# A change to a kernel

A Trainium2 kernel in raw Bass. Each change is traced through the code before it is run; then its result is given, and at the end why.

## The inputs

From the reference program:

~~~python
kernel_name = 'mk_hybrid_d1_jaxref_r8_26ca5f'
~~~

The reference program's inputs, by name, type and shape:

~~~text
L0_attn_a_x: float32 [16, 256, 128]
L0_attn_a_log_A_real: float32 [128, 64]
L0_attn_a_A_imag: float32 [128, 64]
L0_attn_a_C_re: float32 [128, 64]
L0_attn_a_C_im: float32 [128, 64]
L0_attn_a_log_dt: float32 [128]
L0_attn_a_D: float32 [128]
L0_attn_a_ln_w: float32 [128]
L0_attn_a_ln_b: float32 [128]
L0_attn_b_Wqkv: float32 [128, 384]
L0_attn_b_Wout: float32 [128, 128]
L0_ffn_gate_w: float32 [128, 8]
L0_ffn_gate_b: float32 [8]
L0_ffn_w1: float32 [8, 128, 512]
L0_ffn_b1: float32 [8, 512]
L0_ffn_w2: float32 [8, 512, 128]
L0_ffn_b2: float32 [8, 128]
L0_ffn_ws1: float32 [128, 512]
L0_ffn_bs1: float32 [512]
L0_ffn_ws2: float32 [512, 128]
L0_ffn_bs2: float32 [128]
~~~

## The kernel

This version passes the check below. Parts that the changes do not touch are left out, as marked.

~~~python
from contextlib import ExitStack
import numpy as np
import concourse.bass as bass
from concourse import mybir
ALU = mybir.AluOpType
ACT = mybir.ActivationFunctionType
AX = mybir.AxisListType
F32 = mybir.dt.float32
F16 = mybir.dt.float16
BF16 = mybir.dt.bfloat16
I32 = mybir.dt.int32
P = 128
D = 128
NB, SEQ = 16, 256
NT = NB * SEQ // P
TPB = SEQ // P
BANK = 512
# ... lines 18 to 28 left out
NE, HID = 8, 512
NX = NE + 1
MT = HID // P
GT = BANK // P
NG = NT // GT
WS = 1024.0
UN = 8
TS = 2 * P
# ... lines 37 to 39 left out
GRP = 8
NGRP = NT // GRP
ROUTED_IN_ATTENTION = NGRP - 1
STRIDE = NT * P + TS
# ... lines 44 to 46 left out
GH, HG = 4, 4
# ... lines 48 to 51 left out
CT = 8
# ... lines 53 to 88 left out
def front_stage(nc, t):
    with ExitStack() as ctx:
        sem = stage_semaphores(nc, ctx, "c_")
        scratch = t.arena
        at = [0]
        def carve(*shape):
            n = int(np.prod(shape))
            v = scratch[:, at[0]:at[0] + n]
            at[0] += n
            if len(shape) == 2:
                v = v.rearrange("p (a b) -> p a b", b=shape[1])
            if len(shape) == 3:
                v = v.rearrange("p (a b c) -> p a b c", b=shape[1], c=shape[2])
            return v
# ... lines 103 to 130 left out
        ps = t.psum
# ... lines 132 to 158 left out
        up_mm, hidden, split, down_mm, merged, high, primed = (sem(n) for n in (
            "up_mm", "hidden", "split", "down_mm", "merged", "high", "primed"))
# ... lines 161 to 165 left out
        route = route_program(nc, t, sem, scratch[:, early_at + rows_words:])
# ... lines 167 to 175 left out
        def _(sp):
# ... lines 177 to 206 left out
            for r in regs:
                row = sp.snap(r, min_val=0, max_val=NE * STRIDE - TS)
# ... lines 209 to 214 left out
        def _(pool):
# ... lines 216 to 298 left out
        def _(act):
# ... lines 300 to 330 left out
            def normalise(g):
                act.wait_ge(x_nmr, g + 1)
                for i in range(GRP * g, GRP * g + GRP):
                    ins = nc.scalar.activation(XN[:, i, :], t.RES[:, i, :], ACT.Identity,
                                               bias=m_n.nmr[:, i:i + 1], scale=m_n.rstd[:, i:i + 1])
                ins.then_inc(xn_ready, 1)
# ... lines 337 to 347 left out
            def normal(g):
# ... lines 349 to 355 left out
                nc.scalar.activation(t.ROWS[:, s, 0:D], XN[:, s, :], ACT.Copy).then_inc(row_high, 1)
            def gelu(g):
                act.wait_ge(split, g + 1)
# ... lines 359 to 363 left out
                nc.scalar.activation(H16[:, g % 2, 0], HF[:, g % 2], ACT.Copy).then_inc(high, 1)
# ... lines 365 to 368 left out
            for q in range(4):
                act.wait_ge(kdig_mm, q + 1)
                nc.scalar.activation(KDIG[0:LF, :, 32 * q:32 * q + 32],
                                     ps[4 + q][0:LF, :].rearrange("a (h b) -> a b h", b=LF),
                                     ACT.Copy, scale=2.0).then_inc(kdig_sb, 1)
            normalise(1)
            act.wait_ge(klag_mm, 1)
            nc.scalar.activation(KLAG, ps[5][:, 0:SEQ].rearrange("p (t h) -> p t h", h=D), ACT.Copy).then_inc(klag_sb, 1)
# ... lines 377 to 383 left out
            for k in range(2):
                act.wait_ge(halves_mm, k + 1)
                nc.scalar.activation(t.XT[:, k, 0:GRP * P], ps[k].bitcast(F16), ACT.Copy).then_inc(halves, 1)
# ... lines 387 to 400 left out
        def _(pe):
# ... lines 402 to 427 left out
            def down(g):
                pe.wait_ge(split, g + 3)
                pe.wait_ge(merged, g + 1)
                for j in range(GT):
                    out = ps[4 + g % 2][:, D * j:D * j + D]
                    for m in range(MT):
                        js = slice(P * j, P * j + P)
# ... lines 435 to 439 left out
            def gate(g):
                if g == 0:
                    pe.wait_ge(halves, 2)
                else:
                    pe.wait_ge(turned[g], 16 * GRP)
                    route.logits_taken(pe, g - 1)
                    route.ranks_taken(pe, g - 1)
                route.gate(pe, g, ps[7])
# ... lines 448 to 504 left out
        def _(dve):
# ... lines 506 to 600 left out
            dve.sem_inc(split, 2)
# ... lines 602 to 633 left out
            def statistics(g):
                for tt in range(TPB):
                    dve.wait_ge(inv_mm, 2 * g + tt + 1)
                    for b in range(CB):
                        ins = dve.bn_stats(t.STATS[:, 4 * tt + b, :], CONV[2 * g + tt][:, D * b:D * b + D])
                link(ins)
                mg = rows_of(t.NRM, NT + 8 * g, NT + 8 * g + 8)
                norm_statistics(dve, link, t.STATS[:, 0:8, :], mg).then_inc(r_var, 1)
            def offsets(g):
                mg = rows_of(t.NRM, NT + 8 * g, NT + 8 * g + 8)
                dve.wait_ge(r_rstd, g + 1)
                stt(mg.nmr, mg.mean, -1.0, mg.rstd, ALU.mult, ALU.mult).then_inc(r_nmr, 1)
# ... lines 646 to 681 left out
            def split_step(g):
                dve.wait_ge(down_mm, g + 1)
                dve.wait_ge(high, g + 1)
                tt_(H16[:, g % 2, 1], HF[:, g % 2], H16[:, g % 2, 0], ALU.subtract).then_inc(split, 1)
# ... lines 686 to 744 left out
def tile_list(t, dve, link, E8, LISTS, ends_set, listed):
# ... lines 746 to 750 left out
    last = t.BASE[0:1, NGRP, :]
    link(tt(COUNT, last, t.BASE[0:1, 0, :], ALU.subtract))
    dve.tensor_copy(t.ENDS, last).then_inc(ends_set, 1)
# ... lines 754 to 772 left out
def route_program(nc, t, sem, scratch):
# ... lines 774 to 797 left out
    def gate(pe, g, bank):
        for j in range(GRP):
            s = slice(P * (GRP * g + j), P * (GRP * g + j + 1))
            for k, (x, w) in enumerate(((t.XTH, t.GWH), (t.XTL, t.GWH), (t.XTH, t.GWL))):
                ins = pe.matmul(bank[:, NE * j:NE * j + NE], x[:, s], w, start=(k == 0), stop=(k == 2))
        ins.then_inc(gate_mm, 1)
    def logits_taken(pe, g):
        pe.wait_ge(logits_read, g - part.first + 1)
    def rank(pe, g, bank):
        pe.wait_ge(zeroed, 1)
        pe.wait_ge(chosen_set, g - part.first + 1)
        pe.matmul(bank[:, 0:n + NE], t.BEFORE, CHOSEN.rearrange("p t e -> p (t e)"), start=True, stop=False, skip_group_check=True)
        for j in range(GRP):
            ins = pe.matmul(bank[:, NE * (j + 1):n + NE], t.ONES16,
                            CHOSEN[:, j:j + 1, :].broadcast_to([P, GRP - j, NE]),
                            start=False, stop=(j == GRP - 1), skip_group_check=True)
        ins.then_inc(rank_mm, 1)
# ... lines 815 to 830 left out
    def second(dve, g):
# ... lines 832 to 840 left out
    def positions(dve, g, bank):
# ... lines 842 to 845 left out
        dve.tensor_tensor(t.BASE[:, g + 1, :], bank[:, n:n + NE], base, ALU.add).then_inc(ranks_read, 1)
# ... lines 847 to 851 left out
    def dispatch_first(pool, g, tiles=range(GRP)):
        done = g - part.first
        pool.wait_ge(placed, done + 1)
        pool.wait_ge(iotas, 1 + 2 * done)
        for i in range(GRP * g + tiles.start, GRP * g + tiles.stop):
            nc.gpsimd.indirect_dma_start(xs, bass.IndirectOffsetOnAxis(ap=t.PLACE[:, 0, i:i + 1], axis=0),
                                         ROWI[:, i, :], None).then_inc(sent[i % GRP // (GRP // 2)], 16)
    def dispatch_second(pool, g, halves=range(2)):
# ... lines 860 to 872 left out
    def sent_all(pool, last):
        for h in range(2):
            pool.wait_ge(sent[h], 16 * GRP * (last - part.first))
    part.first = 0
    part.clear, part.gate, part.logits_taken, part.rank, part.ranks_taken = clear, gate, logits_taken, rank, ranks_taken
    part.largest, part.second, part.chosen = largest, second, chosen
    part.logits, part.select, part.positions, part.place = logits, select, positions, place
    part.dispatch, part.sent_all = dispatch, sent_all
    part.dispatch_first, part.dispatch_second = dispatch_first, dispatch_second
    return part
def batch_norm_program(nc, t, sem, route, first):
# ... lines 884 to 917 left out
    def turn(sp, c):
        sp.wait_ge(rows_set, c - first + 1)
        if c - first >= 4:
            landed(sp, c - 4)
        for i in range(TPB * c, TPB * c + TPB):
            sp.dma_start_transpose(t.XT[:, :, P * i:P * i + P], t.ROWS[:, i, 0:2 * D]).then_inc(turned[(c - first) % 4], 16)
    def landed(eng, c):
        eng.wait_ge(turned[(c - first) % 4], 16 * TPB * ((c - first) // 4 + 1))
    part.gpsimd, part.scalar, part.turn, part.landed = gpsimd, scalar, turn, landed
    return part
def shared_stage(nc, t, tag, first):
    with ExitStack() as ctx:
        sem = stage_semaphores(nc, ctx, f"x{tag}_")
        up_mm, hidden, split, down_mm, merged, high, primed = (sem(n) for n in (
# ... lines 932 to 940 left out
        at = t.arena[:, 4 * MT * BANK:]
# ... lines 942 to 944 left out
        route = route_program(nc, t, sem, at[:, 6 * NE + SLOTS * (NE + 2):])
        route.first = first
# ... lines 947 to 951 left out
        def _(sp):
# ... lines 953 to 959 left out
            for r in regs:
                row = sp.snap(r, min_val=0, max_val=NE * STRIDE - TS)
# ... lines 962 to 966 left out
        def _(pool):
# ... lines 968 to 977 left out
        def _(pe):
# ... lines 979 to 985 left out
            def down(g):
                pe.wait_ge(split, g + 3)
                pe.wait_ge(merged, g + 1)
                for j in range(GT):
                    out = t.psum[4 + g % 2][:, D * j:D * j + D]
                    for m in range(MT):
                        js = slice(P * j, P * j + P)
# ... lines 993 to 1001 left out
            def gate(g):
                pe.wait_ge(turned[g - first], 16 * len(fresh[g - first]))
                if g > first:
                    route.logits_taken(pe, g - 1)
                route.gate(pe, g, t.psum[6])
            def rank(g):
                if g > first:
                    route.ranks_taken(pe, g - 1)
                route.rank(pe, g, t.psum[7])
# ... lines 1011 to 1018 left out
        def _(act):
            def normal(f, tiles):
# ... lines 1021 to 1027 left out
                nc.scalar.activation(t.ROWS[:, s, 0:D], t.XN[:, s, :], ACT.Copy).then_inc(row_high, 1)
# ... lines 1029 to 1033 left out
            for g in range(NG):
                act.wait_ge(split, g + 1)
# ... lines 1036 to 1040 left out
        def _(dve):
# ... lines 1042 to 1047 left out
            dve.sem_inc(split, 2)
# ... lines 1049 to 1064 left out
            def split_step(g):
# ... lines 1066 to 1069 left out
                dve.tensor_tensor(H16[:, g % 2, 1], HF[:, g % 2], H16[:, g % 2, 0], ALU.subtract).then_inc(split, 1)
# ... lines 1071 to 1093 left out
def routed_program(nc, t, tag, sem, back_at):
    part = Bag()
    at = [0]
# ... lines 1097 to 1114 left out
    at[0] = back_at if back_at is not None else at[0]
    BACK = [carve(F32, 2, CT, D) for _ in range(NT // CT)]
# ... lines 1117 to 1120 left out
    up_mm, hidden, high, split, down_mm, y_set = (sem(n) for n in (
        "up_mm", "hidden", "high", "split", "down_mm", "y_set"))
    back_in, primed = [sem(f"back_in{i}") for i in range(NT // CT)], sem("primed")
    ps = t.psum
# ... lines 1125 to 1127 left out
    def after(eng, s, n):
        if not (isinstance(n, int) and n <= 0):
            eng.wait_ge(s, n)
# ... lines 1131 to 1145 left out
        tiles = xs.bitcast(F16)[:, 0:2 * D].rearrange("(s p) r -> s p r", p=TS)
# ... lines 1147 to 1172 left out
    def tensor(pe):
# ... lines 1174 to 1195 left out
        def body(k, first, last):
            mine = expert_values(pe, k, 0)
            late = expert_values(pe, k, 1)
# ... lines 1199 to 1220 left out
    def vector(dve):
        def take_out(k, i, e):
            n = k * UN + i
            after(dve, down_mm, n + 1)
            after(dve, y_out[i % 4], written(k, i) - 16 * NHALF)
            dve.tensor_tensor(Y[i % 4], ps[6 + i % 2][:, 0:NHALF * D].rearrange("p (h d) -> p h d", d=D),
                              t.B2[:, e, :].rearrange("p (o d) -> p o d", o=1).broadcast_to([P, NHALF, D]), ALU.add).then_inc(y_set, 1)
        def fetch_bias(i, e):
            dve.tensor_copy(BIAS[i % 4], t.B1[:, e, :]).then_inc(bias_set, 1)
        def body(k, first, last):
            ahead = expert_values(dve, k, 2)
            late = expert_values(dve, k, 1)
# ... lines 1233 to 1237 left out
            for i in range(tiles_of(last)):
# ... lines 1239 to 1243 left out
                dve.tensor_tensor(H16[i % 4][:, 1], HF[i % 2], H16[i % 4][:, 0], ALU.subtract).then_inc(split, 1)
# ... lines 1245 to 1264 left out
        ins = dve.scalar_tensor_tensor(res, routed.BACK[c][:, 0, i % CT], t.WEIGHT[:, 0, i:i + 1], res, ALU.mult, ALU.add)
    return ins
def weigh_second(nc, t, routed, c, tiles):
    for i in tiles:
        row = routed.BACK[c][:, 1, i % CT]
        ins = nc.scalar.activation(row, row, ACT.Copy, scale=t.WEIGHT[:, 1, i:i + 1])
    return ins
def last_stage(nc, t, store):
    with ExitStack() as ctx:
# ... lines 1274 to 1280 left out
        def _(sp):
# ... lines 1282 to 1287 left out
        def _(pool):
            routed.gpsimd(pool)
        @block.tensor
        def _(pe):
            routed.tensor(pe)
        @block.scalar
        def _(act):
# ... lines 1295 to 1300 left out
        def _(dve):
# ... lines 1302 to 1311 left out
def middle_program(nc, t, sem, routed):
    first_added, second_weighted, summed = sem("d_first_added"), sem("d_second_weighted"), sem("d_summed")
    link_step, stats_in, rooted, nmr = sem("d_link"), sem("d_stats"), sem("d_rooted"), sem("d_nmr")
    xn_act, xn_dve, turned, high, low = sem("d_xn_act"), sem("d_xn_dve"), sem("d_turned"), sem("d_high"), sem("d_low")
    part = Bag()
    part.low = low
# ... lines 1318 to 1326 left out
    def second(k):
# ... lines 1328 to 1335 left out
    def weigh(act, k):
        act.wait_ge(routed.back_in[chunk(k)], 32)
        weigh_second(nc, t, routed, chunk(k), tiles(k)).then_inc(second_weighted, 1)
    def first(dve, k):
        dve.wait_ge(routed.back_in[chunk(k)], 32)
        weigh_first(dve, t, routed, chunk(k), tiles(k)).then_inc(first_added, 1)
    def add(dve, k):
        dve.wait_ge(first_added, k + 1)
        dve.wait_ge(second_weighted, k + 1)
        dve.tensor_tensor(t.RES[:, rows(k), :], t.RES[:, rows(k), :], second(k), ALU.add).then_inc(summed, 1)
    def statistics(dve, k):
        dve.wait_ge(summed, k + 1)
        for i in tiles(k):
            ins = dve.bn_stats(t.RSTATS[:, i, :], t.RES[:, i, :])
        link_dve(dve, ins)
        norm_statistics(dve, lambda x: link_dve(dve, x), t.RSTATS[:, rows(k), :], numbers(k)).then_inc(stats_in, 1)
# ... lines 1352 to 1355 left out
    def offsets(dve, k):
        m = numbers(k)
        dve.wait_ge(rooted, k + 1)
        dve.scalar_tensor_tensor(m.nmr, m.mean, -1.0, m.rstd, ALU.mult, ALU.mult).then_inc(nmr, 1)
    def normal_dve(dve, k):
        m, first = numbers(k), PIECES[k][0]
# ... lines 1362 to 1367 left out
        m, first = numbers(k), PIECES[k][0]
# ... lines 1369 to 1373 left out
    def bank(q):
        return t.psum[4 + q] if q < 4 else t.psum[1]
    def turn(pe, q):
# ... lines 1377 to 1380 left out
        if q > 4:
            pe.wait_ge(low, q)
# ... lines 1383 to 1385 left out
    def highs(act, q):
        act.wait_ge(turned, q + 1)
        nc.scalar.activation(t.XTH[:, BANK * q:BANK * (q + 1)], bank(q), ACT.Copy).then_inc(high, 1)
    def lows(dve, q):
        dve.wait_ge(high, q + 1)
        s = slice(BANK * q, BANK * (q + 1))
        dve.tensor_tensor(t.XTL[:, s], bank(q), t.XTH[:, s], ALU.subtract).then_inc(low, 1)
    part.weigh, part.first, part.add, part.statistics, part.root = weigh, first, add, statistics, root
    part.offsets, part.normal_dve, part.normal = offsets, normal_dve, normal
    part.turn, part.highs, part.lows = turn, highs, lows
    return part
def attention_stage(nc, t):
    with ExitStack() as ctx:
        sem = stage_semaphores(nc, ctx, "a_")
        routed = routed_program(nc, t, "f", sem, ARENA - BACK_WORDS)
        middle = middle_program(nc, t, sem, routed)
        at = [0]
# ... lines 1403 to 1412 left out
        KST = [carve(F16, HG, SEQ) for _ in range(3)]
        DENSE = [carve(F16, 4, SEQ) for _ in range(2)]
        PR = [carve(F32, 3, BANK) for _ in range(2)]
# ... lines 1416 to 1427 stand in the diff
        XH = t.XTH.rearrange("p (b n) -> p b n", n=SEQ)
# ... lines 1429 to 1434 stand in the diff
            "proj", "v_mm", "highs_set", "parts", "vset", "m_mm", "m_red", "m16", "mt_mm", "mrow_set"))
        dense_out, qk_in = [sem(f"dense_out{i}") for i in range(2)], [sem(f"qk_in{i}") for i in range(3)]
        mrow_in = [sem(f"mrow_in{h}") for h in range(2)]
        (st_mm, exps, av_mm, ot_set, ft_mm, att, fa_mm, att_hi, att_lo, fo_mm, added) = (sem(n) for n in (
            "st_mm", "exps", "av_mm", "ot_set", "ft_mm", "att", "fa_mm", "att_hi", "att_lo", "fo_mm", "added"))
        block = ctx.enter_context(nc.Block())
        def after(eng, s, n):
            if not (isinstance(n, int) and n <= 0):
                eng.wait_ge(s, n)
        assert at[0] + ROUTE_WORDS <= ARENA - BACK_WORDS
# ... lines 1445 to 1456 stand in the diff
        def _(sp):
            for r in range(3):
                sp.dma_start(t.dram["spread"][r][:, 3], t.dram["fixed_rows"]).then_inc(consts_in, 16)
            routed.sync(sp)
            sp.wait_ge(consts_in, 48)
# ... lines 1462 to 1486 stand in the diff
                    load_qk(b + 2)
            body(-2, 0, STAGES[-2])
            pipeline(sp, body)
            for c in range(NB - 5, NB - 1):
                batches.landed(sp, c)
        @block.gpsimd
        def _(pool):
            words = [v.rearrange("p G g n -> p (G g n)").bitcast(F32) for v in QPAD]
            for v in (*words, V32[0], V32[1], IDB, MASKB, MASKT):
# ... lines 1496 to 1501 left out
            nc.gpsimd.affine_select(out=MASKB, in_=MASKB, compare_op=ALU.is_ge, fill=-1.0e30, base=0,
                                    pattern=[[0, GH], [-1, P]], channel_multiplier=1).then_inc(masks, 1)
            nc.gpsimd.affine_select(out=MASKT, in_=MASKT, compare_op=ALU.is_ge, fill=-1.0e30, base=0,
                                    pattern=[[0, GH], [1, P]], channel_multiplier=-1).then_inc(masks, 1)
            routed.gpsimd(pool)
            for k in range(len(PIECES)):
                middle.root(pool, k)
            route.clear(pool)
# ... lines 1510 to 1519 stand in the diff
            def project(c):
                if c < TPB:
                    pe.wait_ge(middle.low, 1)
                for k in range(2):
                    out, ws = ps[0][:, SEQ * k:SEQ * k + SEQ], slice(D * k, D * k + D)
                    for i, (w, x) in enumerate(((t.QKWH, XH), (t.QKWH, XL), (t.QKWL, XH))):
                        ins = pe.matmul(out, w[:, ws], x[:, c, :], start=(i == 0), stop=(i == 2))
                ins.then_inc(proj, 1)
            def values(c):
# ... lines 1529 to 1563 stand in the diff
                    after(pe, mrow_in[G // 2], 64 * b + 64)
                if b == 0 and G == 0:
                    pe.wait_ge(middle.low, 4)
                after(pe, exps, 4 * b + G)
# ... lines 1568 to 1583 stand in the diff
                    early = PR[G % 2][:, g // 2, SEQ * (g % 2):SEQ * (g % 2) + SEQ]
                    late = PR[G % 2][:, 2, P * g:P * g + P]
                    pe.matmul(out, V32[q][:, 0, 4 * G + g, :], early, start=True, stop=False)
                    ins = pe.matmul(out[:, P:2 * P], V32[q][:, 1, 4 * G + g, :], late, start=False, stop=True)
                ins.then_inc(av_mm, 1)
            def turn_back(b, q, tile):
                if tile == 0:
                    after(pe, ot_set, 2 * b + 2)
                    after(pe, added, b)
                else:
                    after(pe, att, 2 * b + 1)
                for G in range(HG):
                    ins = pe.transpose(ps[1][:, P * G:P * G + P], OT[q][:, G, P * tile:P * tile + P], t.ID)
                ins.then_inc(ft_mm, 1)
            def turn_out(b):
                after(pe, att, 2 * b + 2)
                for tile in range(TPB):
                    ins = pe.transpose(ps[1][:, P * tile:P * tile + P], ATT[:, tile, :], t.ID)
                ins.then_inc(fa_mm, 1)
            def project_out(b):
                after(pe, att_lo, b + 1)
                for tile in range(TPB):
                    js, out = slice(P * tile, P * tile + P), slice(SEQ + P * tile, SEQ + P * tile + P)
                    for i, (x, w) in enumerate(((ATH, t.VOWH), (ATL, t.VOWH), (ATH, t.VOWL))):
# ... lines 1608 to 1614 stand in the diff
                    if G == 0 and second:
                        if first:
                            after(pe, parts, b + 2)
                        if gate_group(b - 1) is not None:
# ... lines 1619 to 1669 stand in the diff
            middle.turn(pe, 1)
            pe.wait_ge(cast, 1)
            pipeline(pe, body)
        @block.scalar
        def _(act):
# ... lines 1675 to 1684 left out
            def highs(c):
                after(act, proj, c + 1)
                if c >= 2:
                    act.wait_ge(dense_out[c % 2], 48 * (c // 2))
                nc.scalar.activation(DENSE[c % 2][:, 1:3], ps[0].rearrange("p (k n) -> p k n", n=SEQ), ACT.Copy).then_inc(highs_set, 1)
            def store_qk(c):
                to = t.dram["spread"][c % 3].rearrange("k c d g G n -> c (d g G) k n")
                words = DENSE[c % 2].rearrange("p k n -> p (k n)").bitcast(F32).rearrange("p (k n) -> p k n", k=4)
                if c >= 3:
                    act.wait_ge(qk_in[c % 3], 80 * (c // 3))
                act.wait_ge(parts, c + 1)
                act.dma_start(to[0], words[:, 1:3]).then_inc(dense_out[c % 2], 16)
                act.dma_start(to[1], words[:, 1:4:2]).then_inc(dense_out[c % 2], 16)
# ... lines 1698 to 1711 stand in the diff
                after(act, av_mm, 4 * b + 2 * half + 2)
                nc.scalar.activation(OT[q][:, 2 * half:2 * half + 2, :], ps[4].rearrange("p (g n) -> p g n", n=SEQ),
                                     ACT.Copy).then_inc(ot_set, 1)
            def out_high(b):
# ... lines 1716 to 1722 stand in the diff
                    if G == 2 and first:
# ... lines 1724 to 1739 stand in the diff
                    if b == -1 and G == 3:
                        middle.normal(act, 3)
                    if b == 0:
# ... lines 1743 to 1750 stand in the diff
            middle.weigh(act, 3)
            middle.weigh(act, 4)
# ... lines 1753 to 1755 left out
        def _(dve):
# ... lines 1757 to 1764 left out
            middle.statistics(dve, 1)
            middle.lows(dve, 0)
            middle.first(dve, 2)
            tt, ts, stt = dve.tensor_tensor, dve.tensor_scalar, dve.scalar_tensor_tensor
            def split(c):
# ... lines 1770 to 1789 stand in the diff
            def normalise(b, tile):
                after(dve, ft_mm, 2 * b + tile + 1)
                src = ps[1].rearrange("p (h d) -> p h d", d=32)
                dve.reciprocal(RC[:, tile, :], src[:, :, 8]).then_inc(rc_set, 1)
                dve.wait_ge(rc_set, 2 * b + tile + 1)
                tt(ATT[:, tile, :].rearrange("p (h d) -> p h d", d=8), src[:, :, 0:8],
                   RC[:, tile, :].rearrange("p (h o) -> p h o", o=1).broadcast_to([P, NH, 8]), ALU.mult).then_inc(att, 1)
            def statistics(b):
                after(dve, added, b + 1)
                for tile in range(TPB):
                    ins = dve.bn_stats(t.RSTATS[:, TPB * b + tile, :], t.RES[:, TPB * b + tile, :])
                ins.then_inc(row_stats, 1)
            def out_low(b):
                after(dve, att_hi, b + 1)
                tt(ATL, ps[1][:, 0:SEQ], ATH, ALU.subtract).then_inc(att_lo, 1)
            def add(b):
# ... lines 1806 to 1821 stand in the diff
                        route.largest(dve, rank_group(b))
                    if G == 1 and rank_group(b) is not None:
                        route.second(dve, rank_group(b))
                    if G == 2 and rank_group(b) is not None:
                        route.chosen(dve, rank_group(b))
                    if G == HG - 1 and rank_group(b) is not None:
                        route.positions(dve, rank_group(b), ps[0])
                    if G == 0 and rank_group(b - 1) is not None:
# ... lines 1830 to 1853 stand in the diff
            middle.normal_dve(dve, 1)
            middle.add(dve, 2)
            middle.statistics(dve, 2)
            middle.lows(dve, 1)
            middle.first(dve, 3)
            middle.offsets(dve, 2)
            middle.add(dve, 3)
            pipeline(dve, body)
def host_tables():
# ... lines 1863 to 1881 left out
    c["rank"] = np.tile(np.arange(NE, 0, -1.0), (P, 1))
# ... lines 1883 to 1896 left out
def build(nc, dram):
    with ExitStack() as ctx:
        t = Bag()
        t.dram = dram
        def sb(name, shape, dt=F32):
            return ctx.enter_context(nc.sbuf_tensor(name, shape, dt))
# ... lines 1903 to 1909 left out
        t.psum_all = ctx.enter_context(nc.psum_tensor("banks", [P, 8, BANK], F32))[:]
# ... lines 1911 to 1921 left out
        t.ID16, t.ONES16, t.BEFORE = sb("ID16", [P, P], F16)[:], sb("ONES16", [P, P], F16)[:], sb("BEFORE", [P, P], F16)[:]
# ... lines 1923 to 1967 left out
~~~

## The check

Each version is built for the chip and then run in the instruction-level simulator with its race detector on. The run must end, and the outputs must be finite and agree with the reference within bounds. A version can fail by a data race, a semaphore race, a deadlock, NaN or inf, wrong values, a read of memory that it has not written, or a refusal by the build. The simulator fills memory that was never written with NaN and refuses most reads of bytes that still belong to an earlier tile.

## Change 1, to the kernel above

~~~diff
--- before.py
+++ after.py
@@ -1416,12 +1416,12 @@
         OT = [carve(F32, HG, SEQ) for _ in range(2)]
         ATT = carve(F32, TPB, D)
         ATH, ATL = carve(F16, SEQ), carve(F16, SEQ)
-        MX = carve(F32, 2, TPB, GH, 2)
-        M16 = carve(F16, 2, TPB, GH, 2, 2)
-        MROW = [carve(F16, SEQ) for _ in range(2)]
+        MX = carve(F32, 2, TPB, 2, GH)
+        M16 = carve(F16, 2, TPB, 2, GH, 2)
+        MROW = [carve(F16, 2, SEQ) for _ in range(2)]
         RC = carve(F32, TPB, NH)
         at[0] = max(at[0], routed.words)
-        QPAD = [carve(F16, HG, GH, SEQ) for _ in range(3)]
+        QPAD = [carve(F16, 2, HG, SEQ) for _ in range(3)]
         V32 = [carve(F32, TPB, NH, 32) for _ in range(2)]
         IDB, MASKB, MASKT = carve(BF16, P), carve(BF16, GH, P), carve(BF16, GH, P)
         ID16 = t.ID16
@@ -1429,6 +1429,10 @@
         XL = t.XTL.rearrange("p (b n) -> p b n", n=SEQ)
         RESB = t.RES.rearrange("p (b t) d -> p b (t d)", t=TPB)
         ps = t.psum
+        HALF = P // 2
+        PAIR = [slice(HALF * a, HALF * a + HALF) for a in range(2)]
+        SPAN = P // GH
+        MAX_ROW = 26
         (consts_in, cleared, masks, cast, m_high, rc_set) = (sem(n) for n in (
             "consts_in", "cleared", "masks", "cast", "m_high", "rc_set"))
         (proj, v_mm, highs_set, parts, vset, m_mm, m_red, m16, mt_mm, mrow_set) = (sem(n) for n in (
@@ -1445,12 +1449,12 @@
         route = route_program(nc, t, sem, t.arena[:, at[0]:])
         batches = batch_norm_program(nc, t, sem, route, 0)
         row_stats, turned_batch = sem("row_stats"), sem("turned_batch")
-        STAGES = {b: (0 <= b < NB, -1 <= b < NB - 1, b < NB - 2, 1 <= b) for b in range(-2, NB + 1)}
+        STAGES = {b: (0 <= b < NB, -1 <= b < NB - 1, b < NB - 2, 1 <= b <= NB, 2 <= b) for b in range(-2, NB + 2)}
         def pipeline(eng, body):
-            for b in range(-1, NB + 1):
+            for b in range(-1, NB + 2):
                 body(b, b % 2, STAGES[b])
         def gate_group(b):
-            return (b - 5) // 4 if b >= 5 and (b - 5) % 4 == 0 and (b - 5) // 4 < ROUTED_IN_ATTENTION else None
+            return (b - 6) // 4 if b >= 6 and (b - 6) % 4 == 0 and (b - 6) // 4 < ROUTED_IN_ATTENTION else None
         def rank_group(b):
             return gate_group(b - 1)
         @block.sync
@@ -1462,25 +1466,25 @@
             sp.wait_ge(cleared, 8)
             def load_qk(c):
                 sp.wait_ge(dense_out[c % 2], 48 * (c // 2 + 1))
-                after(sp, st_mm, 4 * (c - 2))
+                after(sp, st_mm, 8 * (c - 2))
                 q, k = (t.dram["spread"][c % 3][i] for i in range(2))
-                sp.dma_start(KST[c % 3].bitcast(F32), k.rearrange("c d g G n -> (c d g) G n")).then_inc(qk_in[c % 3], 16)
+                sp.dma_start(KST[c % 3].bitcast(F32).rearrange("p G n -> p (G n)"),
+                             k.rearrange("c d g G n -> g (c d) (G n)")).then_inc(qk_in[c % 3], 16)
                 q = q.rearrange("c d g G n -> g (c d) G n")
                 for g in range(GH):
-                    sp.dma_start(QPAD[c % 3][g:P:GH, :, g, :].bitcast(F32), q[g]).then_inc(qk_in[c % 3], 16)
+                    sp.dma_start(QPAD[c % 3][SPAN * g:SPAN * g + SPAN, g % 2, :, :].bitcast(F32), q[g]).then_inc(qk_in[c % 3], 16)
             def spread_m(c, r, h):
                 after(sp, mrow_set, 2 * c + h + 1)
                 for g in range(GH):
-                    row = GH * 26 + g
-                    sp.dma_start(QPAD[c % 3][row:row + GH + 1:GH, 2 * h:2 * h + 2, g, :],
-                                 MROW[h][4 * g:4 * g + 4, :]).then_inc(mrow_in[h], 16)
+                    row = SPAN * g + MAX_ROW
+                    sp.dma_start(QPAD[c % 3][row:row + 2, g % 2, 2 * h:2 * h + 2, :],
+                                 MROW[h][2 * g:2 * g + 2]).then_inc(mrow_in[h], 16)
             def body(b, q, stages):
-                second, first, projections, output = stages
+                second, first, projections, output, last = stages
                 if second:
                     spread_m(b, q, 1)
-                if 2 <= b <= NB:
-                    sp.wait_ge(v_mm, b - 1)
-                    batches.turn(sp, b - 2)
+                if 3 <= b <= NB + 1:
+                    batches.turn(sp, b - 3)
                 if first:
                     spread_m(b + 1, 1 - q, 0)
                 if projections:
@@ -1510,10 +1514,11 @@
             for c in range(NB - 1):
                 pool.wait_ge(row_stats, c + 1)
                 batches.gpsimd(pool, c)
-                if c >= 5 and (c - 5) % 4 == 0:
-                    route.dispatch_first(pool, (c - 5) // 4)
                 if c >= 6 and (c - 6) % 4 == 0:
-                    route.dispatch_second(pool, (c - 6) // 4)
+                    route.dispatch_first(pool, (c - 6) // 4)
+                if c >= 7 and (c - 7) % 4 == 0:
+                    route.dispatch_second(pool, (c - 7) // 4)
+            route.dispatch_second(pool, ROUTED_IN_ATTENTION - 1)
             route.sent_all(pool, ROUTED_IN_ATTENTION)
         @block.tensor
         def _(pe):
@@ -1529,35 +1534,28 @@
                 for tile in range(TPB):
                     js = slice(P * tile, P * tile + P)
                     for i, (x, w) in enumerate(((XH, t.VOWH), (XL, t.VOWH), (XH, t.VOWL))):
-                        ins = pe.matmul(ps[1][:, js], x[:, c, js], w[:, 0:D], start=(i == 0), stop=(i == 2))
+                        ins = pe.matmul(ps[0][:, js], x[:, c, js], w[:, 0:D], start=(i == 0), stop=(i == 2))
                 ins.then_inc(v_mm, 1)
-            def maxima(c, r, G, blocks):
-                if G == 0 and 0 in blocks:
+            def maxima(c, G, tile):
+                first = 1 - tile
+                if G == 0 and first == 0:
                     after(pe, qk_in[c % 3], 80 * (c // 3 + 1))
-                for k in blocks:
-                    n = 3 * G + k
-                    bank = ps[2 + n % 2]
-                    after(pe, m_red, 12 * c + n - 1)
-                    if k == 0:
-                        pe.matmul(bank, IDB, MASKB.rearrange("p g n -> p (g n)"), start=True, stop=False)
-                        for g in range(GH):
-                            ins = pe.matmul(bank[:, P * g:P * g + P], QPAD[c % 3][:, G, g, 0:P], KST[c % 3][:, G, 0:P],
-                                            start=False, stop=(g == GH - 1))
-                    else:
-                        out = bank.rearrange("p (h t n) -> p h t n", t=TPB, n=P)
-                        pe.matmul(out[:, :, 1, :], IDB, MASKB[:, 0:2, :], start=True, stop=False, skip_group_check=True)
-                        for h in range(2):
-                            g = 2 * (k - 1) + h
-                            for tile in range(TPB):
-                                ins = pe.matmul(out[:, h, tile, :], QPAD[c % 3][:, G, g, P:2 * P],
-                                                KST[c % 3][:, G, P * tile:P * tile + P], start=False,
-                                                stop=(h == 1 and tile == 1), skip_group_check=True)
-                    ins.then_inc(m_mm, 1)
+                after(pe, m_red, 8 * c + 2 * G + first)
+                keys, queries = P * tile + P, slice(P * tile, P * tile + P)
+                for a in range(2):
+                    out = ps[2 + a][:, 0:2 * keys].rearrange("p (s n) -> p s n", n=keys)[:, :, P * tile:P * tile + P]
+                    pe.matmul(out, IDB, MASKB[:, 0:2, :], start=True, stop=False, skip_group_check=True)
+                for s in range(2):
+                    for a in range(2):
+                        ins = pe.matmul(ps[2 + a][:, keys * s:keys * s + keys], QPAD[c % 3][PAIR[a], s, G, queries],
+                                        KST[c % 3][PAIR[a], G, 0:keys], start=False, stop=(s == 1), skip_group_check=True)
+                ins.then_inc(m_mm, 1)
             def turn_maxima(c, h):
                 after(pe, m16, 2 * c + h + 1)
-                for tile in range(TPB):
-                    ins = pe.transpose(ps[0].bitcast(F16)[0:16, P * tile:P * tile + P],
-                                       M16[:, h, tile].rearrange("p g c h -> p (g c h)"), ID16)
+                for i in range(2):
+                    for tile in range(TPB):
+                        ins = pe.transpose(ps[0].bitcast(F16)[0:8, SEQ * i + P * tile:SEQ * i + P * tile + P],
+                                           M16[:, h, tile, i].rearrange("p g c -> p (g c)"), ID16)
                 ins.then_inc(mt_mm, 1)
             def scores(b, q, G):
                 if G % 2 == 0:
@@ -1568,16 +1566,24 @@
                 for a in range(2):
                     out = ps[5 + a].rearrange("p (h t n) -> p h t n", t=TPB, n=P)
                     pe.matmul(out[:, :, 0, :], IDB, MASKT[:, 0:2, :], start=True, stop=False, skip_group_check=True)
-                    pe.matmul(ps[5 + a], KST[b % 3][:, G, 0:P], QPAD[b % 3][:, G, 2 * a:2 * a + 2, :], start=False, stop=True,
-                              skip_group_check=True)
-                pe.matmul(ps[7], IDB, MASKT.rearrange("p g n -> p (g n)"), start=True, stop=False)
-                pe.matmul(ps[7], KST[b % 3][:, G, P:2 * P], QPAD[b % 3][:, G, :, P:2 * P], start=False, stop=True).then_inc(st_mm, 1)
+                pe.matmul(ps[7], IDB, MASKT.rearrange("p g n -> p (g n)"), start=True, stop=False, skip_group_check=True)
+                def early(a):
+                    return pe.matmul(ps[5 + a], KST[b % 3][PAIR[a], G, 0:P], QPAD[b % 3][PAIR[a], :, G, :], start=False,
+                                     stop=True, skip_group_check=True)
+                def late(a):
+                    return pe.matmul(ps[7][:, SEQ * a:SEQ * a + SEQ], KST[b % 3][PAIR[a], G, P:2 * P],
+                                     QPAD[b % 3][PAIR[a], :, G, P:2 * P], start=False, stop=True, skip_group_check=True)
+                late(1).then_inc(st_mm, 1)
+                early(0)
+                early(1)
+                pe.wait_ge(st_mm, 8 * b + 2 * G + 1)
+                late(0).then_inc(st_mm, 1)
             def weigh(b, q, G):
                 after(pe, exps, 4 * b + G + 1)
                 if G == 0:
                     after(pe, vset, b + 1)
                 if G % 2 == 0:
-                    after(pe, ot_set, 2 * b - 1 + G // 2)
+                    after(pe, ot_set, 2 * b + G // 2)
                 half = ps[4][:, SEQ * (G % 2):SEQ * (G % 2) + SEQ]
                 for g in range(GH):
                     out = half[32 * g:32 * g + 32, :]
@@ -1608,7 +1614,7 @@
                         ins = pe.matmul(ps[1][:, out], x[:, js], w[:, D:2 * D], start=(i == 0), stop=(i == 2))
                 ins.then_inc(fo_mm, 1)
             def body(b, q, stages):
-                second, first, projections, output = stages
+                second, first, projections, output, last = stages
                 for G in range(HG):
                     if second:
                         scores(b, q, G)
@@ -1619,51 +1625,52 @@
                             route.logits_taken(pe, gate_group(b - 1))
                         if rank_group(b - 1) is not None:
                             route.ranks_taken(pe, rank_group(b - 1))
-                        after(pe, mrow_set, 2 * b + 1)
+                        after(pe, vset, b + 1)
                         turn_maxima(b, 1)
                     if G == 2 and first:
+                        after(pe, mrow_set, 2 * b + 2)
                         if projections:
                             after(pe, parts, b + 3)
                         turn_maxima(b + 1, 0)
-                    if isinstance(b, int) and b == -1 and G == 0:
+                    if G == 0 and output:
+                        weigh(b - 1, 1 - q, HG - 1)
+                    if G >= 1 and second:
+                        weigh(b, q, G - 1)
+                    if b == -1 and G == 0:
                         pe.wait_ge(masks, 5)
                     if first:
-                        maxima(b + 1, 1 - q, G, (0, 1))
-                    if projections and G == 0:
+                        maxima(b + 1, G, 1)
+                    if projections and G == 1:
                         after(pe, mrow_set, 2 * b + 2)
                         after(pe, parts, b + 2)
                         project(b + 2)
+                    if G == 0 and last:
+                        project_out(b - 2)
+                    if b == 1 and G == 0:
+                        pe.wait_ge(middle.low, NG)
+                    if G == HG - 1 and first:
+                        after(pe, mrow_set, 2 * b + 3)
+                        values(b + 1)
+                    if output:
+                        if 1 <= G <= TPB:
+                            turn_back(b - 1, 1 - q, G - 1)
+                        elif G == 3:
+                            turn_out(b - 1)
+                    if G == HG - 1 and gate_group(b) is not None:
+                        for c in range(4 * gate_group(b), 4 * gate_group(b) + 4):
+                            batches.landed(pe, c)
+                        after(pe, vset, min(b + 2, NB))
+                        route.gate(pe, gate_group(b), ps[0])
+                    if G == HG - 1 and rank_group(b) is not None:
+                        after(pe, vset, min(b + 2, NB))
+                        route.rank(pe, rank_group(b), ps[0])
                     if first:
-                        maxima(b + 1, 1 - q, G, (2,))
+                        maxima(b + 1, G, 0)
                     if b == -1 and G == 0:
                         middle.turn(pe, 2)
                         middle.turn(pe, 3)
-                    if output:
-                        if G == 0 and second:
-                            after(pe, vset, b + 1)
-                        if G < TPB:
-                            turn_back(b - 1, 1 - q, G)
-                        elif G == 2:
-                            turn_out(b - 1)
-                        else:
-                            project_out(b - 1)
-                    if second:
-                        weigh(b, q, G)
-                    if G == HG - 1 and gate_group(b) is not None:
-                        for c in range(4 * gate_group(b), 4 * gate_group(b) + 4):
-                            batches.landed(pe, c)
-                        after(pe, mrow_set, 2 * b + 3)
-                        route.gate(pe, gate_group(b), ps[0])
-                    if G == HG - 1 and rank_group(b) is not None:
-                        after(pe, mrow_set, 2 * b + 3)
-                        route.rank(pe, rank_group(b), ps[0])
                     if b == 0:
                         middle.turn(pe, 4 + G)
-                    if first and G == HG - 1:
-                        after(pe, added, b)
-                        if b == 0:
-                            pe.wait_ge(middle.low, NG)
-                        values(b + 1)
             routed.tensor(pe)
             middle.turn(pe, 0)
             body(-2, 0, STAGES[-2])
@@ -1698,14 +1705,15 @@
                 act.dma_start(to[2], words[:, 0:3:2]).then_inc(dense_out[c % 2], 16)
             def values(c, r):
                 after(act, v_mm, c + 1)
-                nc.scalar.activation(V32[r][:, :, :, 0:8], ps[1][:, 0:SEQ].rearrange("p (t h d) -> p t h d", t=TPB, d=8),
+                nc.scalar.activation(V32[r][:, :, :, 0:8], ps[0][:, 0:SEQ].rearrange("p (t h d) -> p t h d", t=TPB, d=8),
                                      ACT.Copy).then_inc(vset, 1)
             def maxima_rows(c, h):
                 after(act, mt_mm, 2 * c + h + 1)
                 after(act, mrow_in[h], 64 * c)
-                nc.scalar.activation(MROW[h][0:16, :], ps[0].bitcast(F16)[0:16, 0:SEQ], ACT.Copy).then_inc(mrow_set, 1)
+                nc.scalar.activation(MROW[h][0:8], ps[0].bitcast(F16)[0:8, 0:2 * SEQ].rearrange("p (h n) -> p h n", n=SEQ),
+                                     ACT.Copy).then_inc(mrow_set, 1)
             def expo(b, G):
-                after(act, st_mm, 4 * b + G + 1)
+                after(act, st_mm, 8 * b + 2 * G + 2)
                 after(act, av_mm, 4 * b + G - 1)
                 nc.scalar.activation(PR[G % 2], t.psum_all[:, 5:8, :], ACT.Exp, scale=1.0 / LOGIT).then_inc(exps, 1)
             def take_out(b, q, half):
@@ -1716,7 +1724,7 @@
                 after(act, fa_mm, b + 1)
                 nc.scalar.activation(ATH, ps[1][:, 0:SEQ], ACT.Copy).then_inc(att_hi, 1)
             def body(b, q, stages):
-                second, first, projections, output = stages
+                second, first, projections, output, last = stages
                 for G in range(HG):
                     if G == 0 and second:
                         maxima_rows(b, 1)
@@ -1724,16 +1732,19 @@
                         maxima_rows(b + 1, 0)
                     if second:
                         expo(b, G)
-                    if projections and G == 0:
+                    if output and G == 0:
+                        take_out(b - 1, 1 - q, 1)
+                    if second and G == 2:
+                        take_out(b, q, 0)
+                    if first and G == HG - 1:
+                        values(b + 1, 1 - q)
+                    if projections and G == 1:
                         highs(b + 2)
-                    if 2 <= b <= NB and G == 1:
+                        store_qk(b + 2)
+                    if output and G == 3:
+                        out_high(b - 1)
+                    if 2 <= b <= NB and G == 3:
                         batches.scalar(act, b - 2)
-                    if projections and G == 1:
-                        store_qk(b + 2)
-                    if output and G == 2:
-                        out_high(b - 1)
-                    if second and G % 2 == 1:
-                        take_out(b, q, G // 2)
                     if b == -1 and G == 0:
                         middle.highs(act, 2)
                         middle.highs(act, 3)
@@ -1743,8 +1754,6 @@
                         middle.highs(act, 4 + G)
                     if b == 0 and G == 1:
                         middle.normal(act, 4)
-                if first:
-                    values(b + 1, 1 - q)
             body(-2, 0, STAGES[-2])
             middle.normal(act, 1)
             middle.highs(act, 1)
@@ -1770,20 +1779,21 @@
                 after(dve, highs_set, c + 1)
                 tt(DENSE[c % 2][:, 0:4:3], ps[0].rearrange("p (k n) -> p k n", n=SEQ), DENSE[c % 2][:, 1:3],
                    ALU.subtract).then_inc(parts, 1)
-            def reduce(c, G):
-                for k in range(3):
-                    n = 3 * G + k
-                    after(dve, m_mm, 12 * c + n + 1)
-                    if k == 0:
-                        out, src = MX[:, G // 2, 0, :, G % 2], ps[2 + n % 2].rearrange("p (g n) -> p g n", n=P)
-                    else:
-                        out, src = MX[:, G // 2, 1, 2 * (k - 1):2 * k, G % 2], ps[2 + n % 2].rearrange("p (g n) -> p g n", n=SEQ)
-                    dve.tensor_reduce(out, src, AX.X, ALU.max).then_inc(m_red, 1)
+            def reduce(c, G, between=lambda: None):
+                for tile in (1, 0):
+                    first = 1 - tile
+                    after(dve, m_mm, 8 * c + 2 * G + first + 1)
+                    keys = P * tile + P
+                    src = t.psum_all[:, 2:4, 0:2 * keys].rearrange("p a (s n) -> p a s n", n=keys)
+                    dve.tensor_reduce(MX[:, G // 2, tile, G % 2, :].rearrange("p (a s) -> p a s", s=2), src, AX.X,
+                                      ALU.max).then_inc(m_red, 1)
+                    if tile == 1:
+                        between()
             def split_maxima(c, h):
-                after(dve, m_red, 12 * c + 6 * h + 6)
+                after(dve, m_red, 8 * c + 4 * h + 4)
                 after(dve, mt_mm, 2 * c + h - 1)
-                mx = MX[:, h].rearrange("p t g h -> p (t g) h")
-                hi_m, lo_m = (M16[:, h, :, :, i, :].rearrange("p t g h -> p (t g) h") for i in range(2))
+                mx = MX[:, h].rearrange("p t h g -> p (t h g)")
+                hi_m, lo_m = (M16[:, h, :, :, :, i].rearrange("p t h g -> p (t h g)") for i in range(2))
                 ts(hi_m, mx, -1.0 / 1024, None, ALU.mult).then_inc(m_high, 1)
                 after(dve, m_high, 2 * c + h + 1)
                 stt(lo_m, mx, -1.0 / 1024, hi_m, ALU.mult, ALU.subtract).then_inc(m16, 1)
@@ -1806,16 +1816,27 @@
                 after(dve, fo_mm, b + 1)
                 stt(RESB[:, b, :], ps[1][:, SEQ:2 * SEQ], 1.0 / (WQ * WQ), RESB[:, b, :], ALU.mult, ALU.add).then_inc(added, 1)
             def body(b, q, stages):
-                second, first, projections, output = stages
+                second, first, projections, output, last = stages
+                def between(G):
+                    if G == 0 and last:
+                        add(b - 2)
+                        if b <= NB:
+                            statistics(b - 2)
+                    if output and 1 <= G <= TPB:
+                        normalise(b - 1, G - 1)
+                    if b == -1 and G == 2:
+                        middle.offsets(dve, 3)
+                        middle.first(dve, 4)
+                        middle.add(dve, 4)
+                    if b == 0 and G == 0:
+                        middle.statistics(dve, 4)
+                    if b == 0 and G == 1:
+                        middle.offsets(dve, 4)
                 for G in range(HG):
                     if first:
-                        reduce(b + 1, G)
-                    if output and G == HG - 1:
-                        add(b - 1)
-                    if projections and G == 0:
-                        split(b + 2)
-                    if output and G == HG - 1:
-                        statistics(b - 1)
+                        reduce(b + 1, G, lambda: between(G))
+                    else:
+                        between(G)
                     if G == HG - 1 and gate_group(b) is not None:
                         route.logits(dve, gate_group(b), ps[0])
                     if G == 0 and rank_group(b) is not None:
@@ -1830,24 +1851,15 @@
                         route.place(dve, rank_group(b - 1))
                     if first and G % 2 == 1:
                         split_maxima(b + 1, G // 2)
-                    if output:
-                        if G < TPB:
-                            normalise(b - 1, G)
-                        elif G == 2:
-                            out_low(b - 1)
+                    if projections and G == 1:
+                        split(b + 2)
+                    if output and G == 3:
+                        out_low(b - 1)
                     if b == -1 and G == 0:
                         middle.statistics(dve, 3)
                     if b == -1 and G == 1:
                         middle.lows(dve, 2)
                         middle.lows(dve, 3)
-                    if b == -1 and G == 2:
-                        middle.offsets(dve, 3)
-                        middle.first(dve, 4)
-                        middle.add(dve, 4)
-                    if b == 0 and G == 0:
-                        middle.statistics(dve, 4)
-                    if b == 0 and G == 1:
-                        middle.offsets(dve, 4)
                     if b == 0:
                         middle.lows(dve, 4 + G)
             body(-2, 0, STAGES[-2])
~~~

### Trace

1. Hunks in order.
- MX, M16, MROW and QPAD are re-laid; PAIR, SPAN and MAX_ROW are new.
- STAGES gains `last` and the loop runs to b=17; gate_group moves from 5 to 6.
- SP: st_mm factor 8, KST and QPAD destinations, spread_m, turn(b-3), and the v_mm wait is removed.
- Pool: dispatches move one batch later.
- PE: values moves to ps[0]; maxima uses banks 2 and 3 together; turn_maxima, scores (bank 7 in two halves), weigh's ot_set count and the body order change.
- ACT: values source, MROW shape, expo count, body order.
- DVE: reduce with `between`, split_maxima views, add and statistics at b-2.

2. Layout. The old partition was GH*cd+g; now it is 32g+cd. KST takes `g (c d) (G n)`, so partition 32g+cd holds key row cd of head g. QPAD rows 32g..32g+31 go to slot g%2, and the other slot keeps the clear's zeros. PAIR[a] holds heads 2a and 2a+1, so slot s selects head 2a+s. The KST copy is [128,512] against [4,32,512] words; the passing spread_m already paired [4,256] with [2,2,256], so equal counts with unequal shapes can build. The clear's `p G g n` still names four dims, and cleared still counts 3+2+3=8.

3. Maxima. Tile 1: keys=256, two slots fill a bank, and the mask writes columns 128..255 of each with start=True. That clears the bank's bits, so the s matmuls overwrite columns 0..127 and add at the mask. Tile 0: keys=128, and the mask covers all 256 columns. Bank 2 gets only row tile a=0 and bank 3 only a=1, after the full-height mask. Different row tiles of one tiling mode must not write one bank and quadrant at the same time (the Trainium skill's page "PSUM — Partial Sum Buffer"); here they do not.

4. Scores are where both row tiles share bank 7. `late(1).then_inc(st_mm, 1)` gives 8b+2G+1, PE waits for exactly that, and only then runs `late(0)`. For b=0, G=0: value 1, then 2, and expo waits for 2. early(0) and early(1) precede late(0), and matmuls complete in program order (the Trainium skill, "TensorE: Matmul & The Clock Gate"). load_qk(c) waits 8*(c-2), the end of scores(c-3), the last reader of slot c%3.

5. Reduce. m_mm and m_red each count 8 per batch. For c=0, G=0 PE waits 0 then 1; DVE waits 1 then 2. Source [P,2,2,keys] goes to MX `(a s)`, g=2a+s. M16 hi/lo is the last dim, so the transpose of `M16[:, h, tile, i]` gives row 2g+c, column 256i+128tile+n. MROW[2g:2g+2] is [2,2,256], which equals the QPAD destination rows 32g+26 and +27, G=2h..2h+1. mrow_in adds 64 per batch, as waited.

6. Does bank 0, now also holding values, get overwritten? Middle trip b=4:
- turn_maxima(4,1) waits parts 6 and vset 5.
- project(6) waits mrow_set 10.
- turn_maxima(5,0) waits parts 7.
- values(5) waits mrow_set 11.
At b=6 gate waits vset 8, and b=7 starts with logits_taken. Rank at 7 waits vset 9; b=8 starts with ranks_taken. At b=14, min(16,16)=16 is reached by values(15). At b=15 turn_maxima waits vset 16. Every reuse has its reader's wait.

7. Bank 4. weigh(b,0) waits ot_set 2b, both take_outs of b-1; the second is ACT's at G=0, waiting av_mm 4b from PE's weigh(b-1,3) at G=0. weigh(b,2) waits 2b+1, from take_out(b,0) at G=2 on av_mm 4b+2, weigh(b,1) at G=2. No circle. V32[1-q] is rewritten after v_mm b+2, which PE issues after weigh(b-1,3), its last reader. PR: expo(b,1) needs av_mm 4b, issued at G=0.

8. Bank 1. project_out(b-2) at G=0 waits att_lo b-1. turn_back(b-1,0) waits added b-1, so add(b-2) has read. Tile 1 waits att 2b-1; turn_out waits att 2b. In the start-up middle.turn 4..7 use ps[1] at b=0, and `b == 1 and G == 0` waits low 8 before turn_back(0). Scores(0) still wait low 4 for banks 4 to 7.

9. Can `between` close a cycle? At G=0 add(b-2) needs project_out, which PE issues before maxima(b+1,0,0). At G=1 normalise needs turn_back(b-1,0), again before the tile 0 maxima; it needs ot_set 2b and added b-1, both from G=0. project(b+2) needs parts b+2 from the earlier body. ACT's store_qk waits for split(b+2), which follows both G=1 reductions; these need no later ACT work. The lambda is called at once, so G is current.

10. Start-up: body(-2) runs project(0) with non-positive waits skipped. At b=-1, maxima(0,0,1) has first=0, so qk_in 80 is waited. values(0) takes mrow_set 1 at G=3, and ACT uses slot 1-1=0.

11. The removed v_mm wait: turn(c) overwrites XT columns of batch c. rows_set(c) follows row_stats, added, att, av_mm and so vset of c. values(c) had finished by then, so order survives by chain. turn covers c=0..14 for b=3..17; at b=6 batch 3 is turned and PE's landed waits for it.

12. Pool: dispatch_first at c=6, 10, 14; second at 7, 11 and after the loop. Place(2) falls in DVE's b=16, and nothing in it waits for pool's next batch.

13. The tail: body 17 gives project_out(15) and add(15). `if b <= NB` drops statistics(15), which the old loop ran at b=16. Pool waits only to row_stats 15, met by c=14. Who reads RSTATS tiles 30 and 31 later? Within the printed attention stage nobody does; the shared stage's statistics lines are left out. If that stage relies on them, stale middle-stage numbers would give finite wrong values. This stays open.

14. Space: QPAD loses 3*1024 words and MROW gains 256, so the arena shrinks. Operands at partitions 0 and 64 with 64 rows are legal row tiles.

15. Weighing. The riskiest new access is late(0) into bank 7 beside late(1); `pe.wait_ge(st_mm, 8 * b + 2 * G + 1)` closes it. The printed lines show no race or cycle. The dropped statistics(15) is the one remaining way to fail, as wrong values. The forecast is a pass.

Verdict before the run: it passes the check (chance of passing: 62 in 100).

### Result

The version passed the check.

## Why change 1 passed

A near version failed with a data race:

~~~text
PsumBankConflict: PSUM bank conflict (core 0): PE WRITE(banks) and the earlier PE WRITE(banks) both use PSUM bank 7, partitions 0-31, and nothing orders them: the earlier instruction is PE instruction #2341 and engine PE is only synchronized with PE instructions through #2330. PSUM collision: two Tensor Engine matmuls from different row tiles (stationary operands at SBUF partitions 64 and 0, tiling mode 64x128) write the same PSUM bank quadrant (partitions 0-127 and 0-127) without ordering. The PE array runs different row tiles of one tiling mode concurrently; on trn2 this is NRT error 1004 (PSUM_COLLISION) at 4 or more fp32 columns per matmul and silently wrong sums at 1-2 columns.
[cut]
~~~

From that version to this one (the hunks that bear on the fault; 12 others are left out):

~~~diff
--- before.py
+++ after.py
@@ -1467,5 +1467,5 @@
             def load_qk(c):
                 sp.wait_ge(dense_out[c % 2], 48 * (c // 2 + 1))
-                after(sp, st_mm, 4 * (c - 2))
+                after(sp, st_mm, 8 * (c - 2))
                 q, k = (t.dram["spread"][c % 3][i] for i in range(2))
                 sp.dma_start(KST[c % 3].bitcast(F32).rearrange("p G n -> p (G n)"),
@@ -1574,7 +1574,8 @@
                     return pe.matmul(ps[7][:, SEQ * a:SEQ * a + SEQ], KST[b % 3][PAIR[a], G, P:2 * P],
                                      QPAD[b % 3][PAIR[a], :, G, P:2 * P], start=False, stop=True, skip_group_check=True)
+                late(1).then_inc(st_mm, 1)
                 early(0)
-                late(1)
                 early(1)
+                pe.wait_ge(st_mm, 8 * b + 2 * G + 1)
                 late(0).then_inc(st_mm, 1)
             def weigh(b, q, G):
@@ -1717,5 +1714,5 @@
                                      ACT.Copy).then_inc(mrow_set, 1)
             def expo(b, G):
-                after(act, st_mm, 4 * b + G + 1)
+                after(act, st_mm, 8 * b + 2 * G + 2)
                 after(act, av_mm, 4 * b + G - 1)
                 nc.scalar.activation(PR[G % 2], t.psum_all[:, 5:8, :], ACT.Exp, scale=1.0 / LOGIT).then_inc(exps, 1)
~~~

The riskiest place is bank 7 in `scores`. The contraction is now cut into `PAIR` halves, so `late(1)` holds its stationary KST rows at partition 64 and `late(0)` at partition 0. Both write all 128 output partitions of bank 7, in different columns. Disjoint columns do not help: the PSUM page and the message both say that different row tiles of one tiling mode may not write one bank and quadrant at the same time.

What keeps it right is `late(1).then_inc(st_mm, 1)` followed by `pe.wait_ge(st_mm, 8 * b + 2 * G + 1)` before `late(0)`. The near version had `late(1)`, `early(1)`, `late(0)` with no wait. Its message names bank 7 and row tiles at partitions 64 and 0, so the pair is likely `late(1)` and `late(0)`. Queue order alone did not protect it.

The second increment doubles the count, which is why `expo` waits for `8 * b + 2 * G + 2` and `load_qk` for `8 * (c - 2)`. `early(0)` and `early(1)` use banks 5 and 6, and in `maxima` each half has its own bank, so neither needs such a wait. The kernel before the change took all 128 partitions as one row tile in every score matmul, so it had no such pair.

On a chip. No chip run of this version is shown, and a pass in the simulator leaves that open.

The trace in hindsight. The forecast was right. Step 4 decided it: it found both row tiles in bank 7 and closed them with the st_mm wait. Its counts recompute: 1 then 2 for b=0, G=0, and 8*(c-2) after `scores(c-3)`. Step 3 rightly found one row tile per bank. The bank 0, bank 4 and bank 1 counts of steps 6 to 8 also hold. Step 11 (rows_set), step 2 (the cleared count) and step 13 rested partly on left-out lines. The pass settles step 13's doubt for the check: dropping `statistics(15)` does no visible harm. The unequal KST DMA shapes of step 2 build as well.

To carry over. When a matmul's contraction is split into row halves, list for each PSUM bank which row tiles write it. Where two of one tiling mode meet in one bank and quadrant, even in disjoint columns, look for a semaphore wait or an explicit drain between the first and the second, and recount every other wait on that semaphore.
